# A change to a kernel

A Trainium2 kernel in raw Bass. Each change is traced through the code before it is run; then its result is given, and at the end why.

## The inputs

From the reference program:

~~~python
kernel_name = 'mk_conv_preact_d4_conv_nchw2048_r4_1588b6'
~~~

The reference program's inputs, by name, type and shape:

~~~text
x: float32 [4, 512, 16, 32]
L0_conv_gate_w: float32 [8, 512]
L0_conv_w1: float32 [8, 1024, 512]
L0_conv_w2: float32 [8, 512, 1024]
L0_conv_w3: float32 [8, 1024, 512]
L1_conv_w3: float32 [512, 1, 3]
L1_conv_w7: float32 [512, 1, 7]
L1_conv_w15: float32 [512, 1, 15]
L1_conv_w_mix: float32 [32, 96]
L2_conv_w3: float32 [512, 1, 3]
L2_conv_w7: float32 [512, 1, 7]
L2_conv_w15: float32 [512, 1, 15]
L2_conv_w_mix: float32 [32, 96]
L3_conv_w3: float32 [512, 1, 3]
L3_conv_w7: float32 [512, 1, 7]
L3_conv_w15: float32 [512, 1, 15]
L3_conv_w_mix: float32 [32, 96]
~~~

## The kernel

This version passes the check below. Parts that the changes do not touch are left out, as marked.

~~~python
import concourse.bass as bass
from concourse import mybir
from contextlib import ExitStack
from dataclasses import dataclass
P = 128
BATCH, SEQ, D, F, E = 4, 512, 512, 1024, 8
QUARTERS = SEQ // P
TILES = BATCH * QUARTERS
TOKENS = BATCH * SEQ
TOP_K = 2
KD = D // P
KF = F // P
HALF = KF // 2
# ... lines 14 to 16 left out
FIRST_BLOCKS = 3
MAX_BLOCKS = (TOP_K * TOKENS + E * (P - 1)) // P + FIRST_BLOCKS - 1
COLUMNS = MAX_BLOCKS + 1
GATE_AT, GATE_WIDTH = 24, 56
FOUND, FOUND_TIMES = 6, 21
# ... lines 22 to 27 left out
GROUPS = D // HD
# ... lines 29 to 31 left out
GROUP_SIZE = GROUP * D
# ... lines 33 to 92 left out
TILE_SLOT = {1: 0, 3: 0, 2: 1, 4: 2, 0: 2, 5: 3, 7: 4, 6: 4}
# ... lines 94 to 128 left out
def build(nc, x, gate_wT, w13T, w2T, taps, mixT, out):
    f32, f32r, i32, u32 = mybir.dt.float32, mybir.dt.float32r, mybir.dt.int32, mybir.dt.uint32
    ALU, ACT, AX = mybir.AluOpType, mybir.ActivationFunctionType, mybir.AxisListType
    acc = nc.dram_tensor("acc", [TOKENS + P, D], f32).ap()
    filters = nc.dram_tensor("filters", [QUARTERS, HD, ROW_OF_FILTERS], f32).ap()
    with ExitStack() as ctx:
        def sb(name, shape, dt=f32):
            return ctx.enter_context(nc.sbuf_tensor(name, shape, dt))
        def sem(name):
            return ctx.enter_context(nc.semaphore(name))
        ident = sb("ident", [P, P])
        group_mean = sb("group_mean", [P, P])
        whole = sb("whole", [P, P])
        y_row = sb("y_row", [P, D])
        to_row = sb("to_row", [P, 1 + COLUMNS], i32)
# ... lines 144 to 146 left out
        lasting = Lasting(ident, group_mean, whole, y_row, to_row, put, row_value, table, sem("filters_out"), sem("up_done"),
                          sem("down_done"), sem("w13_ok"), sem("w2_ok"), sem("added"), sem("sp_passed"), sem("pair_end_ok"))
# ... lines 149 to 152 left out
class Lasting:
    ident: object
# ... lines 155 to 164 left out
    w13_ok: object
# ... lines 166 to 169 left out
def last_block_of(eng, table, e, following=0):
    return eng.value_load(table[0:1, bass.ds(e, 1)], min_val=0, max_val=MAX_BLOCKS - 1 - following)
# ... lines 172 to 174 left out
def experts_part(nc, block, lasting_ctx, x, gate_wT, w13T, w2T, acc, taps, mixT, filters, lasting):
    f32, f32r, i32, u32 = mybir.dt.float32, mybir.dt.float32r, mybir.dt.int32, mybir.dt.uint32
    ALU, ACT, AX = mybir.AluOpType, mybir.ActivationFunctionType, mybir.AxisListType
    ident, group_mean, y_row, to_row, put, row_value, table = (
        lasting.ident, lasting.group_mean, lasting.y_row, lasting.to_row, lasting.put, lasting.row_value, lasting.table)
    filters_out, up_done, down_done, w13_ok, w2_ok, added, sp_passed = (
        lasting.filters_out, lasting.up_done, lasting.down_done, lasting.w13_ok, lasting.w2_ok, lasting.added, lasting.sp_passed)
    x_rows = x.rearrange("b (p q) h w -> b p q (h w)", q=QUARTERS)
    x_tokens = x.rearrange("b t h w -> (b t) (h w)")
    normal = nc.dram_tensor("normal", [TOKENS, D], f32).ap()
    normal_rows = normal.rearrange("(b p q) n -> b p q n", b=BATCH, q=QUARTERS)
    with ExitStack() as ctx:
        def sb(name, shape, dt=f32):
            return ctx.enter_context(nc.sbuf_tensor(name, shape, dt))
        def ps(name, shape):
            return ctx.enter_context(nc.psum_tensor(name, shape, f32))
        def sem(name):
            return lasting_ctx.enter_context(nc.semaphore(name))
        front = sb("front", [P, 2 * KD * 2 * F + KD * P], f32r)
        w13_hi, w13_lo = (front[:, n * KD * 2 * F:(n + 1) * KD * 2 * F].rearrange("p (k t n) -> p k t n", k=KD, t=2) for n in range(2))
        xT_hi = front[:, 2 * KD * 2 * F:].rearrange("p (k n) -> p k n", k=KD)
        rows = sb("rows", [P, TILES, D])
# ... lines 197 to 201 left out
        w13_raw = sb("w13_raw", [P, KD, 2, F])
        w2_raw = sb("w2_raw", [P, KF, D])
        with ExitStack() as early:
            late_xT = early.enter_context(nc.sbuf_tensor("late_xT", [P, 2, KD, SEQ], f32))
        w2_hi = sb("w2_hi", [P, KF, D], f32r)
        w2_lo = sb("w2_lo", [P, KF, D], f32r)
        with ExitStack() as early:
            tables = early.enter_context(nc.sbuf_tensor("tables", [P, 2 * KF * P], f32))
        hT_hi = sb("hT_hi", [P, KF, P], f32r)
        hT_lo = sb("hT_lo", [P, KF, P], f32r)
        xT_lo = sb("xT_lo", [P, KD, P], f32r)
        block_row = sb("block_row", [P, D])
# ... lines 214 to 217 left out
        gate_sb = sb("gate_sb", [P, KD, GATE_WIDTH])
        with ExitStack() as early:
            found = early.enter_context(nc.sbuf_tensor("found", [P, BATCH, QUARTERS, FOUND], f32r))
            row_stats = early.enter_context(nc.sbuf_tensor("row_stats", [P, FIRST_BLOCKS, 4], f32))
# ... lines 222 to 230 left out
        mix_sb = late_rows[:, mix_at:mix_at + CHUNKS * 3 * HD].rearrange("p (c s d) -> p c s d", c=CHUNKS, s=3)
        gate_xT = [early_w2.rearrange("p (s k n) -> p s k n", s=2, k=KD)[:, b] for b in range(2)] + [late_xT[:, b] for b in range(2)]
        first_place = w2_lo[:, :, :].rearrange("p k n -> p (k n)").rearrange("p (n i s) -> p n i s", n=2, s=P)
        at_block = [late_rows[:, j * TILES * COLUMNS:(j + 1) * TILES * COLUMNS].rearrange("p (i c) -> p i c", i=TILES) for j in range(TOP_K)]
        rest = TOP_K * TILES * COLUMNS
        slot_row, late_from_here = (late_rows[:, rest + n * P:rest + (n + 1) * P] for n in range(2))
# ... lines 237 to 242 stand in the diff
        row_id = sb("row_id", [P, COLUMNS])
        no_row = sb("no_row", [P, COLUMNS])
        bn = sb("bn", [P, BATCH, QUARTERS, 6])
        mv = sb("mv", [P, BATCH, 2])
        gmv = sb("gmv", [P, BATCH, 2])
        dev = sb("dev", [P, 2, BATCH])
        lane_stats = sb("lane_stats", [P, BATCH, 2])
        spread = sb("spread", [P, 3, BATCH])
        first_row = sb("first_row", [P, FIRST_BLOCKS], i32)
        ids = sb("ids", [P, TILES])
        pad_id = sb("pad_id", [P, 1])
# ... lines 254 to 259 stand in the diff
        from_here = silu[:, 0:P]
        gate_sum = silu[:, P:P + E]
        gate_total = silu[:, P + E:P + 2 * E]
        mean_gate = silu[:, 2 * P:2 * P + BATCH * E].rearrange("p (b e) -> p b e", e=E)
        nblocks = sb("nblocks", [P, 4, E])
        slot_id = sb("slot_id", [P, TOP_K, TILES], i32)
# ... lines 266 to 272 left out
        xT_ps = ps("xT_ps", [P, 512])
        gate_ps = ps("gate_ps", [P, 2, 512])
        up_ps = ps("up_ps", [P, 2, 512])
        hT_ps = ps("hT_ps", [P, KF, P])
        y_ps = ps("y_ps", [P, 512])
# ... lines 278 to 284 left out
        d_step = sem("d_step")
# ... lines 286 to 297 left out
        logits_T_ok = sem("logits_T_ok")
        logits = sem("logits")
        first_mask_ok = sem("first_mask_ok")
        first_ranks = sem("first_ranks")
        first_place_ok = sem("first_place_ok")
        first_found = sem("first_found")
# ... lines 304 to 309 stand in the diff
        table_ready = sem("table_ready")
        found_block_ok = sem("found_block_ok")
        routed = sem("routed")
        values_done = sem("values_done")
        route_ok = sem("route_ok")
        fetch_ok = sem("fetch_ok")
        put_ok = sem("put_ok")
        normal_out = sem("normal_out")
        w13_in = [sem(f"w13_in{k}") for k in range(KD)]
        w2_in = [sem(f"w2_in{k}") for k in range(2)]
# ... lines 320 to 325 stand in the diff
        silu_ok = sem("silu_ok")
        hidden_ok = sem("hidden_ok")
        hT_done = sem("hT_done")
        hT_hi_ok = sem("hT_hi_ok")
        hT_ok = sem("hT_ok")
# ... lines 331 to 340 left out
        def first_bank(n):
            return y_ps if n == 2 else hT_ps[:, n * HALF:(n + 1) * HALF, :].rearrange("p k n -> p (k n)")
        def by_group(q):
            return filters[q, :, q * HD:q * HD + CHUNKS * P // HD * 2 * LAGS].rearrange("r (a n) -> r a n", n=2 * LAGS)
        def load_w13(eng, e, k):
            eng.dma_start(w13_raw[:, k], w13T[bass.ds(e, 1), k].rearrange("o p t n -> (o p) t n"))\
               .then_inc(w13_in[k], 16)
        def load_w2(eng, e, half):
            k = slice(half * KF // 2, (half + 1) * KF // 2)
            eng.dma_start(w2_raw[:, k], w2T[bass.ds(e, 1), :, k].rearrange("o p t n -> (o p) t n"))\
               .then_inc(w2_in[half], 16)
        def later_blocks(eng, new_expert, body, after_first):
            eng.wait_ge(table_ready, 1)
            last = last_block_of(eng, table, 0)
            with eng.If(last > FIRST_BLOCKS - 1):
                with eng.Fori(FIRST_BLOCKS, last + 1) as g:
# ... lines 357 to 366 left out
        @block.sync
        def _(sp):
            for b in range(BATCH):
                sp.dma_start(rows[:, b * QUARTERS:(b + 1) * QUARTERS, 0:D], x_rows[b]).then_inc(x_in[b], 16)
            for k in range(KD):
# ... lines 372 to 379 stand in the diff
            sp.wait_ge(normal_out, 16 * BATCH)
# ... lines 381 to 386 stand in the diff
                    if k >= 2:
                        sp.wait_ge(w13_in[k - 2], 16 * (e + 1))
                    load_w13(sp, e, k)
                for half in range(2):
                    sp.wait_ge(w2_ok, (e - 1) * 2 + half + 1)
                    sp.wait_ge(w13_in[KD - 2 + half], 16 * (e + 1))
                    load_w2(sp, e, half)
                for i in range(2):
                    wait_apart(sp, filter_ok, e * 2 + (i - 1), sp_passed)
                    for q in range(QUARTERS):
                        sp.dma_start(by_group(q)[:, bass.ds(e * 8 + (4 * i - 8), P // HD)],
                                     filter_sb[:, i].rearrange("p s n -> p (s n)")).then_inc(filters_out, 16)
        @block.gpsimd
        def _(pool):
            steps = [0]
            def step(ins):
                steps[0] += 1
                ins.then_inc(pool_step, 1)
                pool.wait_ge(pool_step, steps[0])
            step(nc.gpsimd.memset(ident[:, :], 0.0))
            step(nc.gpsimd.affine_select(out=ident[:, :], in_=ident[:, :], compare_op=ALU.not_equal, fill=1.0,
# ... lines 408 to 430 left out
                                allow_small_or_imprecise_dtypes=True))
            step(nc.gpsimd.iota(rev[:, :], pattern=[[-1, E]], base=E, channel_multiplier=0,
                                allow_small_or_imprecise_dtypes=True))
            step(nc.gpsimd.iota(thresholds[:, :], pattern=[[P, TILES]], base=0, channel_multiplier=0,
                                allow_small_or_imprecise_dtypes=True))
# ... lines 436 to 445 stand in the diff
                wait_apart(pool, fetch_ok, g - (FIRST_BLOCKS - 1), passed)
                gather(fetch[:, 0:1], normal)
            def add_block(g):
                pool.wait_ge(acc_ready, 16)
                wait_apart(pool, added, 16 * (g + 1), y_free)
                nc.gpsimd.tensor_copy(put[:, :], to_row[:, bass.ds(g + 1, 1)]).then_inc(put_ok, 1)
                wait_apart(pool, put_ok, g + 1, passed)
                wait_apart(pool, y_ok, g + 1 + FREE, passed)
                pool.indirect_dma_start(
                    out=acc[:, :], out_offset=bass.IndirectOffsetOnAxis(put[:, 0:1].bitcast(u32), 0),
                    in_=y_row[:, :], in_offset=None, compute_op=ALU.add).then_inc(added, 16)
# ... lines 457 to 473 stand in the diff
            pool.wait_ge(route_ok, 1)
            pool.wait_ge(xT_done, FIRST_BLOCKS)
            fetch_rows(FIRST_BLOCKS)
            pool.wait_ge(values_ok, 1)
            add_block(0)
            def body(e, g, first):
                pool.wait_ge(xT_done, g + 1)
                fetch_rows(g + 1)
                add_block(g - 2)
            later_blocks(pool, lambda e, g: None, body, lambda e, g: None)
            g = last_block_of(pool, table, E - 1)
# ... lines 485 to 491 stand in the diff
            act.dma_start(gate_sb[:, :, :], gate_wT).then_inc(gate_in, 16)
            def copy_gate_xT(b):
                for k in range(KD):
                    act.wait_ge(gxT_ps, KD * b + k + 1)
                    nc.scalar.activation(gate_xT[b][:, k, :], gate_banks[k], ACT.Copy).then_inc(gxT_sb, 1)
            act.wait_ge(pool_step, 2)
            nc.scalar.activation(spread[:, 1, 0:1], ident[:, 0:1], ACT.Sqrt)
# ... lines 499 to 501 left out
            nc.scalar.activation(logits_T[:, :], xT_ps[:, :], ACT.Copy).then_inc(logits_T_ok, 1)
            act.wait_ge(rooted, 1)
            nc.scalar.activation(spread[:, 1, :], spread[:, 0, :], ACT.Sqrt).then_inc(rooted, 1)
            def split_w13(e, g0, chunks=range(KD)):
                for k in chunks:
                    act.wait_ge(w13_in[k], 16 * (e + 1))
# ... lines 508 to 517 stand in the diff
            def after_first(e, g0):
                split_w2(e, g0)
                if not isinstance(e, int):
                    for i in range(2):
                        act.wait_ge(product_ok, e * 2 + (i - 1))
                        nc.scalar.activation(filter_sb[:, i, 0].bitcast(f32r), filter_sb[:, i, 1], ACT.Copy).then_inc(filter_hi_ok, 1)
            def xT_high(g):
                act.wait_ge(xT_done, g + 1)
                nc.scalar.activation(xT_hi[:, :, :].rearrange("p a n -> p (a n)"), xT_ps[:, :], ACT.Copy).then_inc(xT_hi_ok, 1)
# ... lines 527 to 530 left out
            def weigh_y(g):
                act.wait_ge(down_done, g + 1 + FREE)
                act.wait_ge(y_free, g + 1)
                nc.scalar.activation(y_row[:, :], y_ps[:, :], ACT.Copy,
                                     scale=row_value[:, bass.ds(g + 1, 1)]).then_inc(y_ok, 1)
            def silu_of(g):
                act.wait_ge(up_done, KD * (g + 1))
                if not isinstance(g, int) or g:
                    act.wait_ge(hidden_ok, g)
                nc.scalar.activation(silu[:, :].rearrange("p (a n) -> p a n", a=2), gate_ps[:, :, :], ACT.Silu).then_inc(silu_ok, 1)
            def normalise(b):
                act.wait_ge(scales_ok, 1)
                r = rows[:, b * QUARTERS:(b + 1) * QUARTERS, 0:D]
# ... lines 544 to 548 left out
                xT_high(g + 1)
            def load_silu():
                nc.scalar.activation(spread[:, 0, 0:1], spread[:, 0, 0:1], ACT.Silu)
            split_w13(0, 0)
            for b in range(PAIR):
                normalise(b)
# ... lines 555 to 564 stand in the diff
            nc.scalar.activation(best[:, 3, :], best[:, 2, :], ACT.Exp).then_inc(exped, 1)
            load_silu()
            silu_of(1)
            xT_high(2)
            act.wait_ge(down_done, 1 + FREE)
            act.wait_ge(added, 16)
            nc.scalar.activation(y_row[:, :], y_ps[:, :], ACT.Copy).then_inc(y_taken, 1)
# ... lines 572 to 587 left out
        def _(dve):
            steps = [0]
            def step(ins):
                steps[0] += 1
                ins.then_inc(d_step, 1)
                dve.wait_ge(d_step, steps[0])
# ... lines 594 to 598 left out
            def lane_sums(b):
                dve.wait_ge(x_in[b], 16)
                for q in range(QUARTERS):
                    count(nc.vector.bn_stats(bn[:, b, q, :], rows[:, b * QUARTERS + q, 0:D]))
# ... lines 603 to 606 left out
            nc.vector.tensor_reduce(pick_expert[:, :], ident[:, :].rearrange("p (k e) -> p e k", k=KD), axis=AX.X, op=ALU.add).then_inc(pick_expert_ok, 1)
# ... lines 608 to 619 left out
            step(nc.vector.tensor_tensor(dev[:, 0, :], mv[:, :, 0], gmv[:, :, 0], ALU.subtract))
# ... lines 621 to 629 left out
            step(nc.vector.tensor_tensor(lg[:, :, :].rearrange("p (b q) e -> p b q e", q=QUARTERS),
                                         y_ps[:, 0:TILES * E].rearrange("p (q b e) -> p b q e", b=BATCH, e=E),
                                         mean_gate[:, :, None, :].to_broadcast([P, BATCH, QUARTERS, E]), ALU.subtract))
# ... lines 633 to 639 left out
            count(nc.vector.tensor_tensor(found[:, :, :, 3:5], lane_stats[:, :, None, :].to_broadcast(per_row), found[:, :, :, 1:3].bitcast(f32), ALU.subtract))
# ... lines 641 to 646 left out
            step(nc.vector.tensor_tensor(first_slot, first_running, hT_ps[:, 0, 0:TILES], ALU.subtract))
# ... lines 648 to 653 left out
                nc.vector.tensor_tensor(first_place[:, n % 2, t], first_slot_row[:, n, None, :].to_broadcast(wide),
                                        first_slot[:, t, None].to_broadcast(wide), ALU.is_equal).then_inc(first_place_ok, len(quarters))
            def take_first(n):
                bank = first_bank(n)
                dve.wait_ge(first_found, n + 1)
                nc.vector.tensor_scalar(first_row[:, n:n + 1], bank[:, 0:1], -1.0, 0.0, ALU.add, ALU.max).then_inc(first_row_ok, 1)
# ... lines 660 to 668 stand in the diff
                return nc.vector.tensor_tensor(w13_lo[:, k, t], w13_raw[:, k, t], w13_hi[:, k, t].bitcast(f32), ALU.subtract)
            def xT_low(g):
                dve.wait_ge(xT_hi_ok, g + 1)
                nc.vector.tensor_tensor(xT_lo[:, :, :].rearrange("p a n -> p (a n)"), xT_ps[:, :],
                                        xT_hi[:, :, :].rearrange("p a n -> p (a n)").bitcast(f32), ALU.subtract).then_inc(xT_ok, 1)
            def hT_low(g):
                dve.wait_ge(hT_hi_ok, g + 1)
                nc.vector.tensor_tensor(hT_lo[:, :, :], hT_ps[:, :, :], hT_hi[:, :, :].bitcast(f32),
                                        ALU.subtract).then_inc(hT_ok, 1)
            def hide(g):
                dve.wait_ge(silu_ok, g + 1)
                if not isinstance(g, int) or g:
                    dve.wait_ge(hT_done, g)
                nc.vector.tensor_tensor(hidden[:, :].rearrange("p (a n) -> p a n", a=2),
                                        silu[:, :].rearrange("p (a n) -> p a n", a=2), up_ps[:, :, :],
                                        ALU.mult).then_inc(hidden_ok, 1)
            def split_w2(e, g0):
                for half in range(2):
                    dve.wait_ge(w2_hi_ok, 2 * e + (half + 1))
                    k = slice(half * KF // 2, (half + 1) * KF // 2)
                    nc.vector.tensor_tensor(w2_lo[:, k], w2_raw[:, k], w2_hi[:, k].bitcast(f32),
                                            ALU.subtract).then_inc(w2_ok, 1)
            first_places(0, range(0, 2))
            first_places(0, range(2, 4))
            first_places(1, range(0, 1))
            take_first(0)
# ... lines 695 to 712 stand in the diff
                step(nc.vector.tensor_tensor(eq[:, :, :], source[:, :, :], best[:, which, :, None].to_broadcast(bc), ALU.is_equal))
                step(nc.vector.tensor_tensor(score[:, :, :], eq[:, :, :], rev[:, None, :].to_broadcast(bc), ALU.mult))
# ... lines 715 to 720 stand in the diff
            step(nc.vector.tensor_tensor(best[:, 2, :], best[:, 1, :], best[:, 0, :], ALU.subtract))
            nc.vector.tensor_tensor(best[:, 2, :].rearrange("p (b q) -> p b q", q=QUARTERS), best[:, 2, :].rearrange("p (b q) -> p b q", q=QUARTERS),
                                    lane_stats[:, :, 1:2].to_broadcast([P, BATCH, QUARTERS]), ALU.mult).then_inc(gap_ready, 1)
            hT_low(0)
            split_w2(0, 0)
            normalise_rows(2)
            dve.wait_ge(consts, 4)
            def weigh_picks():
                dve.wait_ge(exped, 1)
                step(nc.vector.tensor_scalar(best[:, 4, :], best[:, 3, :], 1.0, None, ALU.add))
                step(nc.vector.reciprocal(best[:, 5, :], best[:, 4, :]))
                step(nc.vector.tensor_tensor(pick_weight[:, 1, :], best[:, 3, :], best[:, 5, :], ALU.mult))
                step(nc.vector.tensor_copy(pick_weight[:, 0, :], best[:, 5, :]))
                step(nc.vector.tensor_copy(weight_part[:, 0], pick_weight[:, :, :]))
# ... lines 735 to 740 stand in the diff
            step(nc.vector.tensor_tensor(over[:, :, :], running[:, :, TILES - 1:TILES].to_broadcast([P, E, TILES]),
                                         thresholds[:, None, :].to_broadcast([P, E, TILES]), ALU.is_gt))
            step(nc.vector.tensor_reduce(nblocks[:, 0, :], over[:, :, :], axis=AX.X, op=ALU.add))
            step(nc.vector.tensor_scalar(nblocks[:, 0, 0:1], nblocks[:, 0, 0:1], float(FIRST_BLOCKS), None, ALU.max))
            step(nc.vector.tensor_tensor_scan(nblocks[:, 1, :], restart[:, 0, 1:1 + E], nblocks[:, 0, :], 0.0, ALU.mult, ALU.add))
            step(nc.vector.tensor_tensor(nblocks[:, 2, :], nblocks[:, 1, :], nblocks[:, 0, :], ALU.subtract))
            for b in range(PAIR):
                end = (b + 1) * QUARTERS
# ... lines 749 to 756 stand in the diff
            step(nc.vector.tensor_scalar(slot_id[:, :, :], slot_id[:, :, :], P - 1, None, ALU.bitwise_and))
            step(nc.vector.tensor_copy(slot_low[:, :, :], slot_id[:, :, :]))
            step(nc.vector.tensor_tensor(slot_base[:, :, :], best[:, 6:8, :], slot_low[:, :, :], ALU.subtract))
            nc.vector.tensor_scalar(table[0:1, 0:E], nblocks[0:1, 1, :], 1.0, None, ALU.subtract).then_inc(table_ready, 1)
            hide(1)
            xT_low(2)
# ... lines 763 to 777 left out
            def take_ids():
                dve.wait_ge(values_done, 1)
                step(nc.vector.tensor_copy(row_id[:, :], xT_ps[:, 0:COLUMNS]))
                step(nc.vector.tensor_scalar(from_row[:, :], row_id[:, :], -1.0, 0.0, ALU.add, ALU.max))
                dve.sem_inc(route_ok, 1)
            def take_targets():
                step(nc.vector.tensor_scalar(no_row[:, :], row_id[:, :], 0.0, None, ALU.is_equal))
                step(nc.vector.tensor_scalar(no_row[:, :], no_row[:, :], pad_id[:, :], None, ALU.mult))
                count(nc.vector.scalar_tensor_tensor(to_row[:, 1:1 + COLUMNS], row_id[:, :], -1.0, no_row[:, :], ALU.add, ALU.add))
# ... lines 787 to 790 left out
            def take_weights():
                step(nc.vector.tensor_copy(row_value[:, 1:1 + COLUMNS], xT_ps[:, COLUMNS:2 * COLUMNS]))
                nc.vector.tensor_tensor(row_value[:, 1:1 + COLUMNS], row_value[:, 1:1 + COLUMNS],
                                        xT_ps[:, 2 * COLUMNS:3 * COLUMNS], ALU.add).then_inc(values_ok, 1)
            def split_w13(e, g0, chunks=range(KD)):
                for k in chunks:
                    dve.wait_ge(w13_hi_ok, KD * e + (k + 1))
                    nc.vector.tensor_tensor(w13_lo[:, k], w13_raw[:, k], w13_hi[:, k].bitcast(f32),
                                            ALU.subtract).then_inc(w13_ok, 1)
            def after_first(e, g0):
                dve.wait_ge(filters_out, e * 128 + (FILTERS_FREE - 128))
                for i in range(2):
                    c = bass.ds(e * 2 + (i - 2), 1)
# ... lines 804 to 812 left out
                split_w2(e, g0)
                for i in range(2):
                    dve.wait_ge(filter_hi_ok, e * 2 + (i - 1))
                    nc.vector.tensor_tensor(filter_sb[:, i, 1].bitcast(f32r), filter_sb[:, i, 1], filter_sb[:, i, 0],
                                            ALU.subtract).then_inc(filter_ok, 1)
            def body(e, g, first):
                hT_low(g - 1)
                hide(g)
                xT_low(g + 1)
# ... lines 822 to 825 left out
            expand_weights(0)
            find_block(1)
            find_place(1)
            flush()
            expand_weights(1)
# ... lines 831 to 840 stand in the diff
            dve.wait_ge(filter_zero, 2)
            later_blocks(dve, split_w13, body, after_first)
            hT_low(last_block_of(dve, table, E - 1))
        @block.tensor
        def _(pe):
# ... lines 846 to 848 left out
            def keep_clock(n):
                for _ in range(n):
                    nc.tensor.matmul(gate_ps[:, 0, 0:256], ident[:, :], rows[:, TILES - 1, 0:256], start=True, stop=True)
            def transpose_batch(b):
                pe.wait_ge(x_in[b], 16)
                for k in range(KD):
                    if b:
                        pe.wait_ge(gxT_sb, KD * (b - 1) + k + 1)
                    for q in range(QUARTERS):
                        last = nc.tensor.transpose(gate_banks[k][:, q * P:(q + 1) * P],
                                                   rows[:, b * QUARTERS + q, k * P:(k + 1) * P], ident[:, :])
                    last.then_inc(gxT_ps, 1)
            def gate_product(b):
                at = GATE_AT - b * E
                for k in range(KD):
                    pe.wait_ge(gxT_sb, KD * b + k + 1)
                    last = nc.tensor.matmul(xT_ps[k * HD:(k + 1) * HD, :], gate_sb[:, k, at:at + HD], gate_xT[b][:, k, :],
                                            start=(b == 0), stop=(b == BATCH - 1))
                last.then_inc(gate_done, 1)
            for _ in range(9):
                nc.tensor.matmul(gate_ps[:, 0, 0:P], ident[:, :], ident[:, :], start=True, stop=True)
# ... lines 870 to 887 left out
            for q in range(QUARTERS):
                last = nc.tensor.matmul(y_ps[:, q * HD:(q + 1) * HD], logits_T[:, q * P:(q + 1) * P], pick_expert[:, :], start=True, stop=True)
# ... lines 890 to 895 left out
            def find_first(n, quarters=range(QUARTERS)):
                pe.wait_ge(first_place_ok, QUARTERS * n + quarters.stop)
                into = first_bank(n)[:, 0:FOUND * FOUND_TIMES].rearrange("p (t v) -> p t v", v=FOUND)
                for i in range(quarters.start * QUARTERS, quarters.stop * QUARTERS):
                    last = nc.tensor.matmul(into, first_place[:, n % 2, i, :], found[:, i // QUARTERS, i % QUARTERS, None, :].to_broadcast([P, FOUND_TIMES, FOUND]),
# ... lines 901 to 910 left out
            def find(j):
                pe.wait_ge(found_block_ok, j + 1)
                for i in range(TILES):
                    last = nc.tensor.matmul(xT_ps[:, 0:FINDINGS * COLUMNS], place[:, j, i, :], found_block[:, j, i].rearrange("p v c -> p (v c)"),
                                            start=(j == 0 and i == 0), stop=(j == TOP_K - 1 and i == TILES - 1))
                return last
            def next_rows(g):
# ... lines 918 to 926 stand in the diff
                    pe.wait_ge(y_ok, g + FREE)
                pe.wait_ge(w2_ok, w2_count)
                pe.wait_ge(hT_hi_ok, g + 1)
                for k in range(KF):
                    for b in (w2_hi, w2_lo):
                        nc.tensor.matmul(y_ps[:, :], hT_hi[:, k, :], b[:, k, :], start=(k == 0 and b is w2_hi), stop=False)
                pe.wait_ge(hT_ok, g + 1)
                for k in range(KF):
                    last = nc.tensor.matmul(y_ps[:, :], hT_lo[:, k, :], w2_hi[:, k, :], start=False, stop=(k == KF - 1))
                last.then_inc(down_done, 1)
            def up_group(k, a, b):
                for t, o in ((0, gate_ps), (1, up_ps)):
                    for n in range(2):
                        last = nc.tensor.matmul(o[:, n, :], a[:, k, :], b[:, k, t, n * 512:(n + 1) * 512],
                                                start=(k == 0 and a is xT_hi and b is w13_hi),
                                                stop=(k == KD - 1 and a is xT_lo))
                return last
            def up_chunk(k):
                for a, b in ((xT_hi, w13_hi), (xT_hi, w13_lo), (xT_lo, w13_hi)):
                    last = up_group(k, a, b)
                last.then_inc(up_done, 1)
            def first_up_chunk(k):
                pe.wait_ge(w13_hi_ok, k + 1)
                up_group(k, xT_hi, w13_hi)
                pe.wait_ge(w13_ok, k + 1)
# ... lines 952 to 954 left out
            def turn_hidden(g):
                pe.wait_ge(hidden_ok, g + 1)
                for k in range(KF):
                    last = nc.tensor.transpose(hT_ps[:, k, :], hidden[:, k * P:(k + 1) * P], ident[:, :])
                last.then_inc(hT_done, 1)
            def body(e, g, first):
                pe.wait_ge(xT_ok, g + 1)
                for k in range(KD):
                    pe.wait_ge(w13_ok, KD * e + (k + 1))
                    up_chunk(k)
# ... lines 965 to 968 left out
            pe.wait_ge(xT_hi_ok, 1)
            for k in range(KD):
                first_up_chunk(k)
            next_rows(1)
            find_first(2)
            turn_hidden(0)
# ... lines 975 to 988 stand in the diff
            up_chunk(0)
            up_chunk(1)
            up_chunk(2)
            find(0)
            up_chunk(3)
# ... lines 994 to 1001 left out
def conv_part(nc, block, lasting_ctx, acc, out, filters, lasting):
    f32, f32r = mybir.dt.float32, mybir.dt.float32r
    ALU, ACT, AX = mybir.AluOpType, mybir.ActivationFunctionType, mybir.AxisListType
    ident, group_mean, whole, filters_out, table = lasting.ident, lasting.group_mean, lasting.whole, lasting.filters_out, lasting.table
# ... lines 1006 to 1010 left out
    with ExitStack() as ctx:
        def sb(name, shape, dt=f32):
            return ctx.enter_context(nc.sbuf_tensor(name, shape, dt))
        def ps(name, shape):
            return ctx.enter_context(nc.psum_tensor(name, shape, f32))
        def sem(name):
            return lasting_ctx.enter_context(nc.semaphore(name))
        split = sb("split", [P, GROUPS, 2, PAIR, LEAD + P, PAIR], f32r)
        stream = sb("stream", [P, GROUPS, COLS])
        rowed = sb("rowed", [P, BATCH, QUARTERS, D])
# ... lines 1021 to 1096 left out
        def _(sp):
            def load_rows(b):
                sp.dma_start(rowed[:, b], acc_rows[b]).then_inc(rows_in[b], 16)
            def load_filters(i):
                l, h = HEAD_SEQUENCE[i]
                if RING_AFTER[i] is not None:
                    sp.wait_ge(head_done, RING_AFTER[i])
                for s, j0, n, taken, count in head_runs(h):
                    at, width = (RING_PLACE[h] + taken) * 2 * P, count * P
                    sp.dma_start(ring[:, at:at + 2 * n * width].bitcast(f32).rearrange("p (a n) -> p a n", n=width),
                                 filter_rows[:, 2 * (l * GROUPS + j0):2 * (l * GROUPS + j0 + n), SCALE_AT[s]:SCALE_AT[s] + width]).then_inc(ring_in[h], 16)
                at = (RING_PLACE[h] + head_windows(h) - 2) * 2 * P
                for half, m in zip((1, 0), head_shared(h)):
                    s, j, count = head_parts(h)[m]
                    begin = SCALE_AT[s] + count * P
                    sp.dma_start(ring[half * P // 2:(half + 1) * P // 2, at:at + 2 * P].bitcast(f32).rearrange("p (a n) -> p a n", n=P),
# ... lines 1113 to 1116 left out
                sp.dma_start(ring[:, at + P:at + 2 * P].bitcast(f32), filter_rows[:, 2 * (l * GROUPS + j) + 1, begin:begin + P]).then_inc(ring_in[h], 16)
                for half in range(2):
                    sp.dma_start(ring[half * P // 2:(half + 1) * P // 2, at:at + P].bitcast(f32),
                                 filter_rows[P // 2:P, 2 * (l * GROUPS + j), begin:begin + P]).then_inc(ring_in[h], 16)
            sp.wait_ge(filters_out, FILTERS_FREE + 16 * QUARTERS * CHUNKS)
            sp.wait_ge(lasting.w2_ok, 2 * E)
            load_filters(0)
            sp.wait_ge(lasting.w13_ok, KD * E)
            sp.wait_ge(lasting.pair_end_ok, 1)
            for b in range(PAIR):
                wait_apart(sp, lasting.added, sp.value_load(table[0:1, E + b:E + b + 1], min_val=16, max_val=16 * (MAX_BLOCKS + 1)), lasting.sp_passed)
                load_rows(b)
            last = last_block_of(sp, table, E - 1)
            wait_apart(sp, lasting.down_done, last + 1 + FREE, lasting.sp_passed)
            sp.wait_ge(rows_in[PAIR - 1], 16)
            load_filters(1)
            wait_apart(sp, lasting.added, 16 * (last + 2), lasting.sp_passed)
# ... lines 1134 to 1138 left out
            for tasks, first, end, bs in STORES:
                sp.wait_ge(placed, tasks)
                for b in bs:
                    sp.dma_start(out_rows[b, :, :, first * HD:end * HD], rowed[:, b, :, first * HD:end * HD]).then_inc(stored, 16)
                    stores += 1
            sp.wait_ge(stored, 16 * stores)
        @block.gpsimd
        def _(pool):
# ... lines 1147 to 1150 left out
            def share(l, i):
                tile, pair = SHARES[i]
                slot = TILE_SLOT[tile]
# ... lines 1154 to 1158 left out
                for half, j in ((1, 2 * tile), (0, 2 * tile + 1)):
                    nc.gpsimd.tensor_copy(both_parts(shared[half * P // 2:(half + 1) * P // 2, slot], pair),
# ... lines 1161 to 1250 left out
        def _(dve):
# ... lines 1252 to 1257 left out
            def lane_centre(b):
# ... lines 1259 to 1262 left out
                nc.vector.tensor_tensor(lane_dev[:, n:n + 1], lane[:, n, 0:1], lane_group[:, b, 0:1], ALU.subtract).then_inc(lane_step, 1)
# ... lines 1264 to 1267 left out
                nc.vector.tensor_scalar(stream[:, :, b * P:(b + 1) * P].rearrange("p j (q d) -> p j q d", d=HD),
                                        rowed[:, b].rearrange("p q (j d) -> p j q d", d=HD),
                                        lane_group[:, b, 0:1], None, ALU.subtract).then_inc(first_ok, 1)
# ... lines 1271 to 1288 left out
            def norm(l, i):
# ... lines 1290 to 1295 left out
                nc.vector.tensor_tensor(t, x, over_spans(mean, pair), ALU.subtract).then_inc(centred, 1)
                dve.wait_ge(centred, n - len(PIECES) + 1)
                nc.vector.tensor_tensor(t, t, over_spans(rstd, pair), ALU.mult).then_inc(normed, 1)
            def low(l, i):
# ... lines 1300 to 1304 left out
                nc.vector.tensor_tensor(split_of(j, 1, pair), by_batch(scaled[n % SCALED][:, columns(pair)], pair),
                                        split_of(j, 0, pair).bitcast(f32), ALU.subtract).then_inc(low_ok, 1)
# ... lines 1307 to 1313 left out
            def reduce(r, last_task, heads, pair):
                if r >= 2:
                    dve.wait_ge(totalled, r - 1)
                into = partial[r % 2]
                dve.wait_ge(summed, last_task + 1)
                nc.vector.tensor_reduce(into[:, 0, spans(pair)],
# ... lines 1320 to 1323 left out
                nc.vector.tensor_reduce(into[:, 1, spans(pair)],
                                        squares[:, first:first + len(heads), columns(pair)].rearrange("p n (g f) -> p g n f", f=SPAN),
                                        axis=AX.XY, op=ALU.add).then_inc(reduced, 1)
            def stats_begin(l, pair):
# ... lines 1328 to 1334 left out
                nc.vector.tensor_tensor(var[:, g], stat_ps[:, 0, 1, g], msq[:, g], ALU.subtract).then_inc(stat_step, 1)
# ... lines 1336 to 1419 left out
        def _(pe):
# ... lines 1421 to 1427 left out
            def spread_lanes(pair):
                pe.wait_ge(lane_step, LANE_STEPS * (pair + 1))
                for b in batches(pair):
                    at = slice(b * P // SPAN, (b + 1) * P // SPAN)
                    ins = nc.tensor.matmul(stat_ps[:, 0, 1, at], lane_rstd[:, b:b + 1].to_broadcast([P, P]), ident[:, 0:P:SPAN], start=True, stop=True)
                ins.then_inc(spread, 1)
            def turn(i):
# ... lines 1435 to 1438 left out
                for b in batches(pair):
                    last = nc.tensor.transpose(turn_ps[i % 2][:, b * P:(b + 1) * P], stream[:, j, b * P:(b + 1) * P], ident[:, :])
                last.then_inc(turned, 1)
            def unturn(n):
# ... lines 1443 to 1447 left out
                for b in batches(pair):
                    last = nc.tensor.transpose(turn_ps[k % 2][:, b * P:(b + 1) * P], stream[:, h, b * P:(b + 1) * P], ident[:, :])
# ... lines 1450 to 1546 left out
def kernel(**inputs):
# ... lines 1548 to 1552 left out
    w13T = np.stack([w.transpose(0, 2, 1).reshape(E, KD, P, F) for w in (w1, w3)], axis=3)
    w2T = w2.transpose(0, 2, 1).reshape(E, KF, P, D).transpose(0, 2, 1, 3)
    gate_wT = np.zeros((P, KD, GATE_WIDTH), np.float32)
    gate_wT[:, :, GATE_AT:GATE_AT + E] = a["L0_conv_gate_w"].T.reshape(KD, P, E).transpose(1, 0, 2)
# ... lines 1557 to 1574 left out
~~~

## The check

Each version is built for the chip and then run in the instruction-level simulator with its race detector on. The run must end, and the outputs must be finite and agree with the reference within bounds. A version can fail by a data race, a semaphore race, a deadlock, NaN or inf, wrong values, a read of memory that it has not written, or a refusal by the build. The simulator fills memory that was never written with NaN and refuses most reads of bytes that still belong to an earlier tile.

## Change 1, to the kernel above

~~~diff
--- before.py
+++ after.py
@@ -237,6 +237,7 @@
         restart = late_rows[:, rest + 2 * P:rest + 3 * P].rearrange("p (e i) -> p e i", i=TILES)
         first_slot_row = tables[:, 0:FIRST_BLOCKS * P].rearrange("p (n s) -> p n s", n=FIRST_BLOCKS)
         rest = FIRST_BLOCKS * P
+        ahead_row = tables[:, KF * P:KF * P + D]
         above, first_mask, first_running, first_slot, first_restart = (tables[:, rest + n * TILES:rest + (n + 1) * TILES] for n in range(5))
         weight_part = sb("weight_part", [P, PARTS_OF_WEIGHT, TOP_K, TILES], f32r)
         pad_row = y_row[:, :]
@@ -254,6 +255,7 @@
         rev = sb("rev", [P, E])
         thresholds = sb("thresholds", [P, TILES])
         eq, score, pick1, pick2, lg2, mask, slot = (scratch[:, n, :].rearrange("p (i e) -> p i e", e=E) for n in range(7))
+        ahead = lg2
         both_picks, both_slots = (scratch[:, n:n + 2, :].rearrange("p j (i e) -> p j i e", e=E) for n in (2, 0))
         over, totals, running = (scratch[:, n, :].rearrange("p (e i) -> p e i", i=TILES) for n in range(7, 10))
         above_first = hidden[:, 0:TILES * E].rearrange("p (i e) -> p i e", e=E)
@@ -304,6 +306,7 @@
         first_row_ok = sem("first_row_ok")
         row_normed = sem("row_normed")
         ranks = sem("ranks")
+        ranks_taken = sem("ranks_taken")
         mask_ready = sem("mask_ready")
         gap_ready = sem("gap_ready")
         exped = sem("exped")
@@ -320,6 +323,7 @@
         w13_hi_ok = sem("w13_hi_ok")
         w2_hi_ok = sem("w2_hi_ok")
         row_in = sem("row_in")
+        ahead_in = sem("ahead_in")
         xT_done = sem("xT_done")
         xT_hi_ok = sem("xT_hi_ok")
         xT_ok = sem("xT_ok")
@@ -372,8 +376,9 @@
                 load_w13(sp, 0, k)
             sp.wait_ge(gate_done, BATCH)
             sp.wait_ge(row_in, 16)
-            for half in range(2):
-                load_w2(sp, 0, half)
+            load_w2(sp, 0, 0)
+            sp.wait_ge(ahead_in, 16)
+            load_w2(sp, 0, 1)
             for b in range(BATCH):
                 sp.wait_ge(normed, b + 1)
                 sp.dma_start(normal_rows[b], rows[:, b * QUARTERS:(b + 1) * QUARTERS, 0:D]).then_inc(normal_out, 16)
@@ -381,6 +386,7 @@
             sp.dma_start(taps_sb, taps).then_inc(taps_in, 16)
             sp.dma_start(mix_sb, mixT).then_inc(taps_in, 16)
             sp.wait_ge(values_done, 1)
+            sp.wait_ge(row_in, 16 * FIRST_BLOCKS)
             with sp.Fori(1, E) as e:
                 for k in range(KD):
                     sp.wait_ge(w13_ok, (e - 1) * KD + k + 1)
@@ -436,10 +442,10 @@
             step(nc.gpsimd.memset(thresholds[:, 0:1], -1.0))
             nc.gpsimd.iota(first_slot_row, pattern=[[P, FIRST_BLOCKS], [1, P]], base=1, channel_multiplier=0,
                            allow_small_or_imprecise_dtypes=True).then_inc(consts, 1)
-            def gather(row, source):
+            def gather(row, source, into=block_row, landed=row_in):
                 pool.indirect_dma_start(
-                    out=block_row[:, :], out_offset=None, in_=source,
-                    in_offset=bass.IndirectOffsetOnAxis(row.bitcast(u32), 0)).then_inc(row_in, 16)
+                    out=into[:, :], out_offset=None, in_=source,
+                    in_offset=bass.IndirectOffsetOnAxis(row.bitcast(u32), 0)).then_inc(landed, 16)
             def fetch_rows(g):
                 at = slice(g, g + 1) if isinstance(g, int) else bass.ds(g, 1)
                 nc.gpsimd.tensor_copy(fetch[:, :], from_row[:, at]).then_inc(fetch_ok, 1)
@@ -457,17 +463,17 @@
             pool.wait_ge(first_row_ok, 1)
             gather(first_row[:, 0:1], x_tokens)
             pool.wait_ge(first_row_ok, 2)
+            gather(first_row[:, 1:2], x_tokens, ahead_row, ahead_in)
+            pool.wait_ge(first_row_ok, 3)
             pool.wait_ge(xT_done, 1)
-            gather(first_row[:, 1:2], x_tokens)
+            gather(first_row[:, 2:3], x_tokens)
             pool.wait_ge(normal_out, 16 * BATCH)
             step(nc.gpsimd.iota(slot_row, pattern=[[1, P]], base=0, channel_multiplier=0, allow_small_or_imprecise_dtypes=True))
             step(nc.gpsimd.memset(restart[:, :, :], 1.0))
             step(nc.gpsimd.memset(restart[:, :, 0:1], 0.0))
             fill_from_here(late_from_here).then_inc(consts, 1)
-            pool.wait_ge(first_row_ok, 3)
-            pool.wait_ge(xT_done, 2)
-            gather(first_row[:, 2:3], x_tokens)
-            pool.wait_ge(row_in, 16 * FIRST_BLOCKS)
+            pool.wait_ge(ahead_in, 16)
+            pool.wait_ge(row_in, 16 * (FIRST_BLOCKS - 1))
             pool.dma_start(acc[TOKENS:TOKENS + P, :], pad_row).then_inc(added, 16)
             pool.dma_start(acc[0:TOKENS, :].rearrange("(p a) n -> p (a n)", p=P),
                            x.rearrange("b (p a) h w -> (b p) (a h w)", a=TOKENS // P)).then_inc(acc_ready, 16)
@@ -485,7 +491,7 @@
             add_block(g - 1)
             add_block(g)
             pool.wait_ge(added, 16 * (g + 2))
-            pool.wait_ge(row_in, 16 * (g + 2))
+            pool.wait_ge(row_in, 16 * (g + 1))
         @block.scalar
         def _(act):
             act.sem_inc(y_ok, FREE)
@@ -508,10 +514,10 @@
                     if not isinstance(e, int):
                         act.wait_ge(up_done, g0 * KD + (k + 1 - KD))
                     nc.scalar.activation(w13_hi[:, k], w13_raw[:, k], ACT.Copy).then_inc(w13_hi_ok, 1)
-            def split_w2(e, g0):
+            def split_w2(e, g0, halves=range(2)):
                 if not isinstance(e, int):
                     act.wait_ge(down_done, g0 + FREE)
-                for half in range(2):
+                for half in halves:
                     act.wait_ge(w2_in[half], 16 * (e + 1))
                     k = slice(half * KF // 2, (half + 1) * KF // 2)
                     nc.scalar.activation(w2_hi[:, k], w2_raw[:, k], ACT.Copy).then_inc(w2_hi_ok, 1)
@@ -555,10 +561,11 @@
             xT_high(0)
             for b in range(PAIR, BATCH):
                 normalise(b)
-            split_w2(0, 0)
+            split_w2(0, 0, range(1))
             load_silu()
             silu_of(0)
             xT_high(1)
+            split_w2(0, 0, range(1, 2))
             act.wait_ge(first_place_ok, 4 * FIRST_BLOCKS)
             hT_high(0)
             act.wait_ge(gap_ready, 1)
@@ -660,9 +667,13 @@
                 step(nc.vector.tensor_copy(row_stats[:, n, 0:2], bank[:, 1:3]))
                 count(nc.vector.tensor_tensor(row_stats[:, n, 2:4], row_stats[:, n, 0:2], bank[:, 3:5], ALU.add))
             def normalise_rows(n):
-                dve.wait_ge(row_in, 16 * (n + 1))
+                if n == 1:
+                    dve.wait_ge(ahead_in, 16)
+                else:
+                    dve.wait_ge(row_in, 16 * max(n, 1))
                 flush()
-                nc.vector.tensor_scalar(block_row[:, :], block_row[:, :], row_stats[:, n, 2:3], row_stats[:, n, 3:4],
+                row = ahead_row if n == 1 else block_row[:, :]
+                nc.vector.tensor_scalar(row, row, row_stats[:, n, 2:3], row_stats[:, n, 3:4],
                                         ALU.subtract, ALU.mult).then_inc(row_normed, 1)
             def first_low(k, t=slice(0, 2)):
                 dve.wait_ge(w13_hi_ok, k + 1)
@@ -695,18 +706,14 @@
             for quarter in range(1, 4):
                 first_places(1, range(quarter, quarter + 1))
             count(first_low(0, slice(0, 1)))
+            take_first(1)
             normalise_rows(0)
             first_low(0, slice(1, 2)).then_inc(w13_ok, 1)
             xT_low(0)
-            first_low(1).then_inc(w13_ok, 1)
-            take_first(1)
-            first_low(2).then_inc(w13_ok, 1)
-            first_low(3).then_inc(w13_ok, 1)
+            for k in range(1, KD):
+                first_low(k).then_inc(w13_ok, 1)
             normalise_rows(1)
             first_places(2, range(0, 4))
-            hide(0)
-            xT_low(1)
-            take_first(2)
             bc = [P, TILES, E]
             def top(source, which, best_of, onehot):
                 step(nc.vector.tensor_reduce(best[:, which, :], source[:, :, :], axis=AX.X, op=ALU.max))
@@ -715,6 +722,9 @@
                 step(nc.vector.tensor_reduce(best[:, best_of, :], score[:, :, :], axis=AX.X, op=ALU.max))
                 step(nc.vector.tensor_tensor(onehot[:, :, :], score[:, :, :], best[:, best_of, :, None].to_broadcast(bc), ALU.is_equal))
             top(lg, 0, 6, pick1)
+            hide(0)
+            xT_low(1)
+            take_first(2)
             step(nc.vector.scalar_tensor_tensor(lg2[:, :, :], pick1[:, :, :], LOW, lg[:, :, :], ALU.mult, ALU.add))
             top(lg2, 1, 7, pick2)
             nc.vector.tensor_tensor(mask[:, :, :], pick1[:, :, :], pick2[:, :, :], ALU.add).then_inc(mask_ready, 1)
@@ -735,6 +745,7 @@
                 count(nc.vector.tensor_tensor(weight_part[:, 1], pick_weight[:, :, :], weight_part[:, 0].bitcast(f32), ALU.subtract))
             dve.wait_ge(ranks, 2)
             step(nc.vector.tensor_scalar(totals[:, :, :], y_ps[:, P:2 * P].rearrange("p (i e) -> p e i", e=E), float(GROUP_SIZE), None, ALU.mult))
+            nc.vector.tensor_copy(ahead, y_ps[:, 0:P].rearrange("p (i e) -> p i e", e=E)).then_inc(ranks_taken, 1)
             step(nc.vector.tensor_tensor_scan(running[:, :, :].rearrange("p e i -> p (e i)"),
                                               restart[:, :, :].rearrange("p e i -> p (e i)"),
                                               totals[:, :, :].rearrange("p e i -> p (e i)"), 0.0, ALU.mult, ALU.add))
@@ -749,8 +760,8 @@
                 count(nc.vector.tensor_scalar(pair_over[0:1, b, :], thresholds[0:1, :], running[0:1, E - 1, end - 1:end], None, ALU.is_lt))
             step(nc.vector.tensor_scalar(nblocks[:, 3, :], nblocks[:, 2, :], float(P), None, ALU.mult))
             step(nc.vector.tensor_tensor(running[:, :, :], running[:, :, :], nblocks[:, 3, :, None].to_broadcast([P, E, TILES]), ALU.add))
-            step(nc.vector.tensor_tensor(slot[:, :, :], running[:, :, :].rearrange("p e i -> p i e"),
-                                         y_ps[:, 0:P].rearrange("p (i e) -> p i e", e=E), ALU.subtract))
+            dve.wait_ge(ranks_taken, 1)
+            step(nc.vector.tensor_tensor(slot[:, :, :], running[:, :, :].rearrange("p e i -> p i e"), ahead, ALU.subtract))
             step(nc.vector.tensor_tensor(both_slots, slot[:, None, :, :].to_broadcast([P, TOP_K, TILES, E]), both_picks, ALU.mult))
             step(nc.vector.tensor_reduce(best[:, 6:8, :], both_slots, axis=AX.X, op=ALU.add))
             step(nc.vector.tensor_copy(slot_id[:, :, :], best[:, 6:8, :]))
@@ -831,10 +842,10 @@
             dve.wait_ge(found_block_ok, TOP_K)
             dve.sem_inc(routed, 1)
             hT_low(1)
+            take_ids()
+            take_weights()
+            take_targets()
             hide(2)
-            take_ids()
-            take_targets()
-            take_weights()
             take_pair_end()
             xT_low(3)
             dve.wait_ge(taps_in, 32)
@@ -918,9 +929,10 @@
                 if isinstance(g, int) and g < FIRST_BLOCKS:
                     pe.wait_ge(row_normed, g + 1)
                 else:
-                    pe.wait_ge(row_in, 16 * (g + 1))
+                    pe.wait_ge(row_in, 16 * g)
+                row = ahead_row if isinstance(g, int) and g == 1 else block_row[:, :]
                 for k in range(KD):
-                    last = nc.tensor.transpose(xT_ps[:, k * P:(k + 1) * P], block_row[:, k * P:(k + 1) * P], ident[:, :])
+                    last = nc.tensor.transpose(xT_ps[:, k * P:(k + 1) * P], row[:, k * P:(k + 1) * P], ident[:, :])
                 last.then_inc(xT_done, 1)
             def down(g, w2_count, taken=False):
                 if not taken:
@@ -975,14 +987,14 @@
             pe.wait_ge(xT_ok, 2)
             up_chunk(0)
             up_chunk(1)
+            up_chunk(2)
             pe.wait_ge(mask_ready, 1)
             pe.wait_ge(consts, 4)
             nc.tensor.matmul(y_ps[:, 0:P], late_from_here, mask[:, :, :].rearrange("p i e -> p (i e)"), start=True, stop=True).then_inc(ranks, 1)
             nc.tensor.matmul(y_ps[:, P:2 * P], whole, mask[:, :, :].rearrange("p i e -> p (i e)"), start=True, stop=True).then_inc(ranks, 1)
-            up_chunk(2)
             up_chunk(3)
             next_rows(2)
-            pe.wait_ge(table_ready, 1)
+            pe.wait_ge(ranks_taken, 1)
             down(0, 2)
             turn_hidden(1)
             pe.wait_ge(xT_ok, 3)
~~~

### Trace

1. Hunks in order.
   - `ahead_row` = `tables[:, 1024:1536]`.
   - `ahead` renames `lg2`, `scratch[:, 4]`.
   - New semaphores `ranks_taken` and `ahead_in`.
   - SP waits `ahead_in` before `load_w2(sp, 0, 1)`, and `row_in` 48 before its Fori.
   - `gather` takes a target and a semaphore. Block 1 goes to `ahead_row`, and block 2's gather moves up. The closing Pool wait becomes `16 * (g + 1)`.
   - ACT splits w2 in two parts, the second after `xT_high(1)`.
   - `normalise_rows` picks buffer and semaphore by n.
   - DVE: `take_first(1)` moves before `normalise_rows(0)`. `hide(0)`, `xT_low(1)` and `take_first(2)` move behind `top(lg, ...)`.
   - Ranks in `y_ps[:, 0:P]` are copied to `ahead`, and `slot` reads the copy.
   - The tail becomes `take_ids`, `take_weights`, `take_targets`, `hide(2)`.
   - PE: `next_rows` counts become `16 * g`, with row from `ahead_row` for g=1. `up_chunk(2)` goes before the ranks, and `down(0, 2)` waits `ranks_taken` in place of `table_ready`.

2. Does `ahead_row` share bytes with something live? `tables` holds 2048 floats and its space is reused by `hT_hi` (1024) and `hT_lo` (1024), so `ahead_row` is the first half of `hT_lo`. The printed early contents of `tables` are `first_slot_row` 0:384 and five 16-wide pieces to 464, all disjoint. `hT_low(0)` waits `hT_hi_ok` 1, which needs `hT_done` 1 from `turn_hidden(0)`. PE issues that after the `next_rows(1)` transposes, and matmuls complete in program order. The overwrite comes after the last read.

3. Who writes `ahead_row` before it is read? The gather is issued after `first_row_ok` 2 and raises `ahead_in` to 16. `normalise_rows(1)` waits for exactly 16, scales in place and raises `row_normed` to 2, and `next_rows(1)` waits for 2. The full DMA increment means the bytes landed.

4. Counts of `row_in`: block 0 gives 16, block 2 gives 32, block 3 gives 48, block g gives 16g.
   - `normalise_rows(0)` waits 16 through `max(n, 1)`, and `normalise_rows(2)` waits 32.
   - `next_rows(3)` waits 48. `next_rows(6)` waits 96 for the gathers 0, 2, 3, 4, 5, 6, which is six of them.
   - At the end the gathers run through block g+1, g+1 of them in all, against `16 * (g + 1)`.
   - The Pool middle wait is 32, plus `ahead_in` 16. Nothing disagrees.

5. Block 2's gather into `block_row` waits `first_row_ok` 3 and `xT_done` 1. The latter means block 0's transposes have ended, and block 1 no longer uses this buffer. No reader of old data remains.

6. Can the early part lock up?
   - `take_first(1)` needs `first_found` 2, and `first_places(1, ...)` for all four quarters stands before it on DVE. The PE calls that run `find_first(1)` are in lines left out, so their place relative to `next_rows(0)` cannot be read.
   - `hide(0)` needs `silu_ok` 1. ACT reaches it after w2 half 0, whose load needs `gate_done` and `row_in` 16. `xT_low(1)` needs `next_rows(1)`, already supplied.
   - The second w2 half needs `ahead_in`.
   - Pool waits for `take_first(2)` before `consts` 4, and DVE reaches `take_first(2)` without `consts` 4.
   - In the printed lines there is no cycle.

7. `y_ps` bank: `find_first(2)` writes it and `take_first(2)` reads it. The ranks matmuls follow `mask_ready`, raised later on DVE with stepped operations in between. DVE waits `ranks` 2, finishes `totals` by `step`, then copies `y_ps[:, 0:P]` and raises `ranks_taken`. `down(0, 2)` starts after that, so both reads are over. The matmuls running meanwhile, `up_chunk(3)` and `next_rows(2)`, use the gate/up and xT banks. The copy is a legal PSUM read by VectorE.

8. Is `ahead` safe on top of `lg2`? `top(lg2, 1, 7, pick2)` is the last reader and its operations are stepped. `both_picks` covers indices 2 and 3, `both_slots` 0 and 1, `slot` 6, and 7 to 9 are `over`, `totals`, `running`. Index 4 stays untouched until `slot` reads it, after `dve.wait_ge(ranks_taken, 1)`.

9. `table_ready` removed from PE: the expert-loop reader waits itself, by `eng.wait_ge(table_ready, 1)` in `later_blocks`. `turn_hidden(1)` is held by `hidden_ok` 2.

10. SP's new wait for `row_in` 48 needs block 3's gather, which needs `route_ok`, `xT_done` 3 and `normal_out` 64. The normal stores and the taps loads are already issued by SP, so this wait needs nothing SP does later.

11. Tail order on DVE. Before: `take_ids`, `take_targets`, `take_weights`. Now `take_weights` comes second. What does its signal stand for? Its last line is `xT_ps[:, 2 * COLUMNS:3 * COLUMNS], ALU.add).then_inc(values_ok, 1)`. `take_targets` writes `to_row[:, 1:1 + COLUMNS]` with a `count(...)` at its end, so no signal of its own name.

12. Who reads `to_row`? Pool runs `pool.wait_ge(values_ok, 1)`, then `add_block(0)`. That waits `acc_ready` 16 and `added` 16, then issues `nc.gpsimd.tensor_copy(put[:, :], to_row[:, bass.ds(g + 1, 1)])`, column 1 for g=0.
    - In the old order `values_ok` was raised after the `to_row` write, by a later DVE instruction with a stepped one between, so it covered the targets.
    - In the new order `values_ok` is 1 while `take_targets` still has two stepped instructions and the `to_row` write ahead.

13. Does another wait close it?
    - `acc_ready` and `added` come from DMAs Pool issued before routing.
    - `route_ok` is raised in `take_ids`, earlier still.
    - `xT_done` 3 is block 2's transposes, and `fetch_ok` is Pool's own.
    - The `y_ok` wait stands after the copy.
    - Pool's printed lines never wait on `d_step`.
    
    Engines run independently unless a semaphore joins them, as the Trainium skill's architecture page says. The DVE write of `to_row` column 1 and the Pool read of it have no order. If Pool comes first it takes an unwritten row index for the scatter.

14. `hide(2)` now follows `values_done`. If PE's left-out lines turned block 2 before the second find there would be a cycle, but those lines are not printed. `row_value` itself is written before `values_ok`.

15. Weighing: buffers, counts and the PSUM hand-over hold. The fault is the unordered pair on `to_row`, present on every schedule as a missing edge. An unwritten read is only its possible consequence, and the deadlock questions rest on unseen lines. The forecast is that the race detector reports the `to_row` write against Pool's copy in `add_block(0)`.

Verdict before the run: it fails with a data race (chance of passing: 5 in 100).

### Result

The version failed with a data race.

~~~text
RaceCondition: Single-core race (core 0)
WRITE(to_row) without proper synchronization with prior op READ(to_row) which is Pool instruction #35, but this WRITE is only synchronized with Pool instructions through #30.
Prior Instruction I-274 :  PL TensorCopy out=[dt.int32@put_set:[[1, 128], [1, 1]]] in=[dt.int32@to_row_set+1:[[43, 128], [1, 1]]]  update:S[put_ok]++1
Current Instruction I-1050 : DVE TensorScalarPtr wait:S[d_step]>=93 out=[dt.int32@to_row_set+1:[[43, 128], [1, 42]]] in=[dt.float32@row_id_set:[[42, 128], [1, 42]], -1, dt.float32@no_row_set:[[42, 128], [1, 42]]] op0=AluOpType.add reverse0=False op1=AluOpType.add reverse1=False apply_transpose=False is_tensor_scalar_addr=False is_scalar_tensor_tensor=True is_tensor_tensor_scan=False negate_second_output=False  update:S[d_step]++1
  Fil
~~~

## Trying a fix

Step 12 found it: DVE I-1050 writes `to_row` after raising `values_ok`, while Pool I-274, instruction #35, reads column 1 in `add_block(0)`; DVE is synchronized only through Pool #30. Pool needs a signal after that write; a second `route_ok` increment preserves early `take_weights`.

~~~diff
--- before.py
+++ after.py
@@ -482,4 +482,5 @@
             fetch_rows(FIRST_BLOCKS)
             pool.wait_ge(values_ok, 1)
+            pool.wait_ge(route_ok, 2)
             add_block(0)
             def body(e, g, first):
@@ -795,5 +796,6 @@
                 step(nc.vector.tensor_scalar(no_row[:, :], row_id[:, :], 0.0, None, ALU.is_equal))
                 step(nc.vector.tensor_scalar(no_row[:, :], no_row[:, :], pad_id[:, :], None, ALU.mult))
-                count(nc.vector.scalar_tensor_tensor(to_row[:, 1:1 + COLUMNS], row_id[:, :], -1.0, no_row[:, :], ALU.add, ALU.add))
+                step(nc.vector.scalar_tensor_tensor(to_row[:, 1:1 + COLUMNS], row_id[:, :], -1.0, no_row[:, :], ALU.add, ALU.add))
+                dve.sem_inc(route_ok, 1)
             def take_pair_end():
                 step(nc.vector.tensor_reduce(pair_end[0:1, :], pair_over[0:1, :, :], axis=AX.X, op=ALU.add))
~~~

`step` waits for the `to_row` write, and only then does `route_ok` reach 2, so Pool's copy follows it. The wait for 1 stays sound because the second increment is ordered after the first. DVE needs nothing from Pool between `values_ok` and that increment, so no printed cycle appears. The remaining risk is a later fault hidden by this race, perhaps in the left-out tail or the moved `hide(2)`. Chance of passing: 85 in 100.

The patched version passed the check.

The run confirms that ordering Pool's copy after the `to_row` write removes the race, and that no later fault shows; the patched version was not run on a chip. The patch cures the fault and keeps `take_weights` ahead of `take_targets`. `step` in place of `count` holds DVE for the write before `hide(2)`. The retained `values_ok` wait is no longer what protects `to_row`.

## Why change 1 failed

The rule is in the Trainium skill's architecture page: engines run in parallel and synchronize only through semaphores. A signal therefore covers only what was finished before it was raised.

Before the change, the stepped copy at the head of `take_weights` made DVE wait for `d_step` past the increment of the target write. `values_ok`, raised after that copy, therefore covered `to_row` as well as the weights. That `count` also advances the number that `step` waits for rests on lines left out; the message shows only that the write increments `d_step`. The `route_ok` increment in `take_ids` covers `from_row` but not `to_row`.

A chip could be harmed too: Pool can copy stale row indices into `put` and scatter `y_row` to wrong rows of `acc` (not run).

The trace in hindsight. The forecast was right, and steps 11 to 13 decided it. Steps 6 and 14 left deadlock doubts on left-out PE lines. The patched version keeps `hide(2)` after the three takes and keeps the early order, and it passes, which settles both for the simulator.

To carry over. When calls that write several tables are reordered, and one semaphore raised by the last of them announces all the tables to another engine, check that every table's write still completes before that increment, or that the reader of that table also waits for a signal raised after its write.
